# A change to a kernel

A Trainium2 kernel in raw Bass. Each change is traced through the code before it is run; then its result is given, and at the end why.

## The inputs

The reference program's inputs, by name, type and shape:

~~~text
L0_attn_x: float32 [2, 2048, 256]
L0_attn_Wq: float32 [256, 256]
L0_attn_Wk: float32 [256, 256]
L0_attn_Wv: float32 [256, 256]
L0_attn_Wo: float32 [256, 256]
L0_ffn_rhs: float32 [256, 256]
~~~

## The kernel

This version passes the check below. Parts that the changes do not touch are left out, as marked.

~~~python
from contextlib import ExitStack
import concourse.bass as bass
from concourse import mybir
ALU = mybir.AluOpType
ACT = mybir.ActivationFunctionType
AX = mybir.AxisListType
F32 = mybir.dt.float32
BF16 = mybir.dt.bfloat16
P = 128
HEADS = 16
LN_EPS = 1e-5
INT8_MAX = 127.0
TINY = 1e-12
NEG = -1.0e30
ROUND = 1.5 * 2.0 ** 23
HG = 4
CH = 512
TPC = CH // P
# ... lines 19 to 22 left out
MAX_SLOTS = 2
PAIR = 2
def at_least(eng, sem, value):
    if not isinstance(value, int) or value > 0:
        eng.wait_ge(sem, value)
# ... lines 28 to 34 left out
def build(nc, x, wq, wk, wv, wo, ffn, out):
    B, T, D = x.shape
    DH = D // HEADS
    SCALE = float(DH) ** -0.5
    GROUPS = B * HEADS // HG
    CHUNKS = T // CH
    TILES = T // P
    HALVES = D // P
    GR = HG * DH
# ... lines 44 to 46 left out
    STEPS = [(c, kb) for c in range(CHUNKS) for kb in range(TPC * (c + 1))]
    NS = len(STEPS)
    FIRST = [STEPS.index((c, 0)) for c in range(CHUNKS)]
    LAST = [FIRST[c] + TPC * (c + 1) - 1 for c in range(CHUNKS)]
    ITEMS = [(i, b, min(CH, P * (i + 1) - CH * b), h)
             for i in range(TILES) for b in range(i // TPC + 1) for h in range(HG // PAIR)]
    NI = len(ITEMS)
    ITEM_COLS = [PAIR * w for _, _, w, _ in ITEMS]
# ... lines 55 to 58 left out
    OWN = 8
    AHEAD = NI - OWN
    EARLY = [c for c in range(CHUNKS) if LAST_ITEM[c] < AHEAD]
    LATE = [c for c in range(CHUNKS) if LAST_ITEM[c] >= AHEAD]
    KIND = ["steady"] * (GROUPS - 2) + ["full", "last"]
    STREAM = dict(
        steady=[(0, n) for n in range(AHEAD, NI)] + [(1, n) for n in range(AHEAD)],
        full=[(0, n) for n in range(AHEAD, NI)] + [(1, n) for n in range(NI)],
        last=[])
    ENDS = B * CHUNKS
    HALF = CH // 2
# ... lines 70 to 85 stand in the diff
                    amax=at["norm"] + 2 * at["gap"], lscale=at["norm"] + 3 * at["gap"], qscale=at["norm"] + 4 * at["gap"],
                    round=at["norm"] + 5 * at["gap"], stats2_0=at["mean2"], stats2_1=at["mean2"] + at["gap"],
                    aggr2=at["mean2"] + 2 * at["gap"], norm2_0=at["norm2"], norm2_1=at["norm2"] + at["gap"])
    SOON_DUE = [dict(steps_of(mean=3, norm=8, mean2=25, norm2=29, gap=1), project0=0, project1=1, rstd1=7, to_int=14, turn=15,
                     product=17, residual2=18, rstd2=28, store=31),
                dict(steps_of(mean=14, norm=19, mean2=31, norm2=35, gap=1), project0=2, project1=3, rstd1=18, to_int=25, turn=26,
# ... lines 92 to 105 stand in the diff
    QW = P // QUADS
    LAG = 2
    LOAD, READ, READ_FROM = 256, 2.5, 340
    PE_END = dict(project0=2048, project1=2048, product=1024, turn=800)
    DVE_END = dict(residual=1650, stats1_0=1000, stats1_1=1000, aggr1=850, norm1_0=1060, norm1_1=1060, amax=1630, lscale=850,
                   qscale=1700, round=1060, stats2_0=1000, stats2_1=1000, aggr2=850, norm2_0=1060, norm2_1=1060)
    def quota(stream, g):
        made = lambda m: PAIR * (max(ITEM_COLS[m] // PAIR, LOAD) + (LOAD if ITEMS[m][1] == ITEMS[m][0] // TPC else 0))
        read = lambda m: READ_FROM + READ * ITEM_COLS[m]
        work = lambda k, parts: sum(cost * len(soon_due(NS * g + k, part)) for part, cost in parts.items())
        def place(pace, early):
            at, done, free, seen, n, out = 0, 0, [0] * MAX_SLOTS, 0, 0, []
            for k, (c, kb) in enumerate(STEPS):
                out.append([])
                for j in range(HG):
                    at += max(CH - skip(c, kb), LOAD)
                    if n < len(stream) and free[n % MAX_SLOTS] <= at + early and seen * pace <= at:
                        at = max(at, free[n % MAX_SLOTS]) + made(stream[n][1])
                        done = max(done, at) + read(stream[n][1])
# ... lines 125 to 129 left out
                done = max(done, at if work(k, DVE_END) else 0) + work(k, DVE_END)
# ... lines 131 to 135 left out
        place = STREAM[KIND[g]].index((on, LAST_ITEM[c]))
        return min(NS - 1, min(k for k in range(NS) if QUOTA[g][k][-1] > place) + 1)
    TURNS = [[(turn_after(g, 0, c), 0, c) for c in LATE] + [(turn_after(g, 1, c), 1, c) for c in EARLY]
             for g in range(GROUPS - 1)] + [[(1 + n, 0, c) for n, c in enumerate(LATE)]]
    for turns in TURNS:
        assert all(k + 3 < FIRST[c] for k, on, c in turns if not on) and turns == sorted(turns, key=lambda t: t[0])
    STACKS_AT = [0, 1, 8, 16]
# ... lines 143 to 156 stand in the diff
    BANKS = 3
    def bank_order():
        order = [("first",)]
        for g in range(GROUPS):
            for k in range(NS):
                order += [("score", g, k, j) for j in range(HG)]
                for part in ("product", "turn", "project0", "project1"):
# ... lines 164 to 166 left out
    USE = bank_order()
    score_use = lambda g, k, j: USE["score", g, k, j]
    maxima_use = lambda g, c: USE.get(("maxima", g, c), 0)
    bank_of = lambda use: use % BANKS
# ... lines 171 to 179 left out
    with ExitStack() as ctx:
        sb = lambda name, shape, dt: ctx.enter_context(nc.sbuf_tensor(name, shape, dt))
        sem = lambda name: ctx.enter_context(nc.semaphore(name))
        ps_max = ctx.enter_context(nc.psum_tensor("ps_max", [P, PAIR * MAX_SLOTS, CH], F32))
        ps_score = ctx.enter_context(nc.psum_tensor("ps_score", [P, BANKS, CH], F32))
        ps_acc = ctx.enter_context(nc.psum_tensor("ps_acc", [P, CH], F32))
        ident = sb("ident", [P, P], F32)
# ... lines 187 to 189 left out
        wT = sb("wT", [P, 4, HALVES, D], F32)
        ffn_q = sb("ffn_q", [P, HALVES, D], BF16)
# ... lines 192 to 206 left out
        accS = sb("accS", [P, 2, CH], F32)
        EYE = 2 * DH
        V_words = V[:, :, :, :].rearrange("p g t r -> p (g t r)")
        end_words = sb("end_slots", [P, 6 * TPC * D], F32)
        W = TPC * D
# ... lines 212 to 241 left out
        made = sem("constants_set")
        room = [(end_words[:, :], 6), (V_words, 6)]
        pieces_of_room = [(buf, n * W) for buf, size in room for n in range(size)]
        slot = lambda m, n, shape, dt, off=0: words(pieces_of_room[SLOT[m] * 3 + n][0],
                                                    pieces_of_room[SLOT[m] * 3 + n][1] + off, shape, dt)
        o_in = lambda m: slot(m, 0, (HALVES, CH), F32)
        inv_in = lambda m: slot(m, 1, (HALVES, CH), F32)
        work = lambda m: slot(m, 2, (TPC, D), F32)
        hid = lambda m: slot(m, 1, (TPC, D), F32)
        hq = lambda m: slot(m, 0, (TPC, D), BF16)
# ... lines 252 to 266 stand in the diff
        stats = sb("stats", [P, SLOTS, 2, TPC, 6], F32)
        moments = sb("moments", [P, SLOTS, 2, TPC, 2], F32)
        var_eps = sb("var_eps", [P, SLOTS, 2, TPC], F32)
        rstd = sb("rstd", [P, SLOTS, 2, TPC], F32)
        minus_half = sb("minus_half", [P, TPH], F32)
        amax3 = sb("amax3", [P, SLOTS, TPC], F32)
        lscale = sb("lscale", [P, SLOTS, TPC], F32)
        linv = sb("linv", [P, SLOTS, TPC], F32)
        slot_sems = lambda name: [sem(f"{name}{n}") for n in range(SLOTS)]
        e_sums, e_back = slot_sems("sums_in"), slot_sems("inverses_out")
        e_in, e_x, e_out = slot_sems("outputs_in"), slot_sems("tokens_in"), slot_sems("results_out")
        e_rec = sem("sums_inverted")
        e_on = sem("outputs_normalised")
        e_y = sem("projected")
        e_res = sem("residual_added")
# ... lines 282 to 286 left out
        e_hq = sem("integers")
        e_turn = sem("integers_turned")
        e_take = sem("turned_copied")
        e_prod = sem("product_in_psum")
        e_scaled = sem("product_scaled")
        e_res2 = sem("second_residual")
        e_half = sem("half_set")
# ... lines 294 to 299 stand in the diff
        s_set = sem("ones_set")
        s_vg = sem("values_in")
        s_low = sem("block_maxima_set")
        s_piece = sem("max_buffer_written")
        s_reduced = sem("max_buffer_read")
        s_comb = sem("head_maxima")
        s_st = sem("score_bank_written")
        s_exp = sem("score_bank_read")
        s_pv = sem("steps_done")
        s_accS = sem("acc_copied")
        s_masked = sem("diagonals_masked")
        s_ost = [sem(f"heads_stored{n}") for n in range(2)]
        s_ms = sem("max_split")
        SL = 16 * len(Q_TERMS)
        OST = 16 * (HG + 1)
        SPLIT = 4
# ... lines 316 to 321 left out
        with nc.Block() as block:
            @block.sync
            def _(sp):
                def load_stack(q, p, c, stack, src, terms, done):
                    for t, a in enumerate(terms):
                        sp.dma_start(stack[DH * t:DH * t + DH, p, c, :, :],
                                     src[a, bass.ds((2 * q + p) * GR, GR), c * CH:c * CH + CH]
                                     .rearrange("(j d) n -> d j n", d=DH)).then_inc(done, 16)
# ... lines 330 to 332 left out
                def load_max_rows(g, p, c):
                    sp.wait_ge(s_ms, splits(g, c))
# ... lines 335 to 337 left out
                def store_heads(g, c):
                    sp.wait_ge(s_accS, CHUNKS * g + c + 1)
                    for j in range(HG):
                        sp.dma_start(heads_out[bass.ds(g * GR + j * DH, DH), c * CH:c * CH + CH],
                                     accS[EYE * j:EYE * j + DH, c % 2, :]).then_inc(s_ost[c % 2], 16)
                    sp.dma_start(row_sums[c, bass.ds(g * HG, HG), :],
                                 accS[DH:P:EYE, c % 2, :]).then_inc(s_ost[c % 2], 16)
                def group(g):
                    q, p = divmod(g, 2)
                    nq, np_ = divmod(g + 1, 2)
                    if g:
                        sp.wait_ge(s_st, score_use(g, 0, 0))
                    for k in range(NS):
                        for at, on, c in TURNS[g]:
# ... lines 352 to 358 stand in the diff
                        if k in STACKS_AT and 0 < g < GROUPS - 1:
                            load_stacks(nq, np_, STACKS_AT.index(k))
                        end_parts(NS * g + k)
                def end_parts(k):
                    for m in chunks_due(k, "sums_in"):
                        sums_in(m)
                    for m in chunks_due(k, "sums_back"):
                        sums_back(m)
                    for m in chunks_due(k, "load"):
                        load(m)
                    for e in due(k, "store"):
                        store_result(e)
# ... lines 371 to 375 left out
                def store_parts(n):
                    b, c = divmod(n, CHUNKS)
                    for u in range(QK_UNITS):
                        sp.wait_ge(part3, QK_UNITS * n + u + 1)
# ... lines 380 to 382 left out
                for n, w in enumerate((wq, wk, wv, wo, ffn)):
                    sp.dma_start(w_nat[:, n], w.rearrange("(h p) m -> p h m", p=P)).then_inc(w_in[n], 16)
# ... lines 385 to 387 left out
                for n in range(XCHUNKS):
# ... lines 389 to 394 left out
                    if n < CHUNKS:
                        sp.wait_ge(stored[n % 2], 16 * QK_UNITS * (n // 2 + 1))
# ... lines 397 to 399 left out
                sp.wait_ge(e_wo_set, 2)
                for j in range(HG):
                    r = P - GR + j * DH
                    sp.dma_start(wo_last[EYE * j:EYE * j + DH, :], wT[r:r + DH, 3, HALVES - 1, :]).then_inc(e_wo, 16)
                for n in range(2):
                    sp.wait_ge(stored[n], 16 * QK_UNITS * XCHUNKS // 2)
                place = lambda m: (m // CHUNKS, m % CHUNKS * CH)
# ... lines 407 to 413 stand in the diff
                        r, n = b * HEADS + h * (HEADS // HALVES), half_rows(m, h)
                        sp.dma_start(inv_in(m)[0:n, h, :], row_inv[m % CHUNKS, r:r + n // DH, :].unsqueeze(1)
                                     .broadcast_to([n // DH, DH, CH])).then_inc(e_in[SLOT[m]], 16)
                        sp.dma_start(o_in(m)[0:n, h, :], heads_out[r * DH:r * DH + n, t0:t0 + CH])\
                            .then_inc(e_in[SLOT[m]], 16)
                    sp.dma_start(work(m), x[b, t0:t0 + CH, :].rearrange("(t p) d -> p t d", p=P))\
                        .then_inc(e_x[SLOT[m]], 16)
                def sums_of(rows, m):
# ... lines 422 to 428 stand in the diff
                def sums_back(m):
                    sp.wait_ge(e_rec, 2 * (m + 1))
                    sp.dma_start(sums_of(row_inv, m), sums[0:sum_rows(m), SLOT[m], :]).then_inc(e_back[SLOT[m]], 16)
                def store_result(e):
                    m, s = divmod(e, 2)
                    b, t0 = place(m)
                    sp.wait_ge(e_norm[1], TPH * (e + 1))
                    sp.dma_start(out[b, t0 + s * HALF:t0 + s * HALF + HALF, :].rearrange("(t p) d -> p t d", p=P),
                                 half_of(work(m), s)).then_inc(e_out[SLOT[m]], 16)
                for g in range(GROUPS):
                    group(g)
# ... lines 440 to 446 stand in the diff
            def _(pe):
                def turn_x(n, h):
                    if h == 0:
                        pe.wait_ge(x_in[n % 2], 16 * (n // 2 + 1))
                        at_least(pe, x_copied_1, n)
                    else:
                        pe.wait_ge(x_copied_0, n + 1)
# ... lines 454 to 506 left out
                def front():
# ... lines 508 to 513 left out
                    done = 0
                    for n in range(XCHUNKS):
                        for u in range(UNITS_X):
# ... lines 517 to 531 left out
                            done = FRONT_QUOTA[n][u]
                        if n == FRONT_TURN:
                            turn_first_maxima()
                def product(bank, w, stack, moving, quads=True, stop=True):
# ... lines 536 to 559 left out
                def turn_maxima(g, c):
                    pe.wait_ge(s_comb, event(g, c) + 1)
                    use = maxima_use(g, c)
# ... lines 563 to 565 left out
                def values(g, k):
                    c, kb = STEPS[k]
                    s = skip(c, kb)
                    pe.wait_ge(s_exp, score_use(g, k, HG - 1) + 1)
# ... lines 570 to 573 left out
                    if kb == TPC * c:
                        pe.wait_ge(s_vg, CHUNKS * g + c + 1)
# ... lines 576 to 579 left out
                def group(g):
# ... lines 581 to 583 left out
                    for k, (c, kb) in enumerate(STEPS):
# ... lines 585 to 589 left out
                        for j in range(HG):
                            use = score_use(g, k, j)
                            at_least(pe, s_exp, use - BANKS + 1)
                            product(ps_score[:, bank_of(use), :], CH - s, KS[:, p, kb // TPC, j, kb % TPC * P:kb % TPC * P + P],
                                    QS[0:KROWS, p, c, j, s:CH]).then_inc(s_st, 1)
# ... lines 595 to 608 left out
                                turn_maxima(g + on, tc)
                def soon_parts(k):
                    for e in soon_due(k, "product"):
                        m, s = divmod(e, 2)
                        use = USE["product", e]
                        pe.wait_ge(s_exp, max(USE["turn", e] + 1, use - BANKS + 1))
                        for t in range(TPH):
# ... lines 616 to 622 stand in the diff
                        use = USE["turn", e]
                        pe.wait_ge(e_hq, e + 1)
                        pe.wait_ge(s_exp, use - BANKS + 1)
                        for t in range(TPH):
                            for h in range(HALVES):
                                y = pe.transpose(ps_score[:, bank_of(use), :].bitcast(BF16)
                                                 [:, h * HALF + t * P:h * HALF + t * P + P],
                                                 half_of(hq(m), s)[:, t, h * P:h * P + P], ident_b[:, :])
                        y.then_inc(s_st, 1)
                    for t in range(TPH):
                        for e in soon_due(k, f"project{t}"):
                            m, s = divmod(e, 2)
                            use, at = USE[f"project{t}", e], s * HALF + t * P
# ... lines 636 to 646 stand in the diff
                        m, s = divmod(e, 2)
                        pe.wait_ge(e_take, late(e) + 1)
                        at_least(pe, e_scaled, TPH * late(e))
# ... lines 650 to 656 stand in the diff
                        pe.wait_ge(e_hq, e + 1)
                        at_least(pe, e_take, late(e))
                        for t in range(TPH):
                            for h in range(HALVES):
# ... lines 661 to 719 stand in the diff
                    act.wait_ge(x_turned, 2 * n + h + 1)
                    if h == 0:
                        at_least(act, v_proj, 2 * (n - 1))
                    act.copy(xT[:, n % 2, h, :], ps_acc[:, :]).then_inc((x_copied_0, x_copied_1)[h], 1)
                def first_part(n, u):
                    q = QK_UNITS * n + u
                    act.wait_ge(proj, q + 1)
                    if u == 0:
                        at_least(act, stored[n % 2], 16 * QK_UNITS * (n // 2))
                    act.copy(parts[:, n % 2, u, 0, :], ps_score[:, u % 3, :]).then_inc(part1, 1)
# ... lines 730 to 740 left out
                def take_first_maxima():
                    act.wait_ge(s_st, 1)
                    act.mul(neg_max[:, 0:len(EARLY), :],
                            ps_score[0:NM, 0, 0:len(EARLY) * P].rearrange("p (c n) -> p c n", n=P), -1.0).then_inc(s_exp, 1)
# ... lines 745 to 755 left out
                                copy_x(n + 1, u // 2)
                        if n == FRONT_TURN:
                            take_first_maxima()
                def take_maxima(g, c):
                    use = maxima_use(g, c)
                    act.wait_ge(s_st, use + 1)
                    at_least(act, s_ms, splits(g - 1, c))
# ... lines 763 to 769 stand in the diff
                        w = CH - skip(c, kb)
                        for j in range(HG):
                            use = score_use(g, k, j)
                            act.wait_ge(s_st, use + 1)
                            if j == 0:
                                at_least(act, s_pv, NS * g + k - 3)
                            act.activation(PR[:, k % 4, j, 0:w], ps_score[:, bank_of(use), 0:w], ACT.Exp,
                                           scale=SCALE).then_inc(s_exp, 1)
# ... lines 778 to 784 left out
                def soon_parts(k):
                    for e in soon_due(k, "product"):
                        m, s = divmod(e, 2)
                        use = USE["product", e]
                        act.wait_ge(s_st, use + 1)
                        for t in range(TPH):
                            at = s * TPH + t
                            y = act.activation(work(m)[:, at, :], ps_score[:, bank_of(use), t * D:t * D + D], ACT.Identity,
                                               scale=lscale[:, SLOT[m], at:at + 1])
                        y.then_inc(s_exp, 1)
                    for e in soon_due(k, "turn"):
                        m, s = divmod(e, 2)
                        use = USE["turn", e]
                        act.wait_ge(s_st, use + 1)
# ... lines 799 to 801 left out
                    for t in range(TPH):
                        for e in soon_due(k, f"project{t}"):
                            m, s = divmod(e, 2)
                            use = USE[f"project{t}", e]
                            act.wait_ge(s_st, use + 1)
                            act.copy(half_of(hid(m), s)[:, t, :], ps_score[:, bank_of(use), 0:D]).then_inc(s_exp, 1)
                def end_parts(k):
                    for e in late_due(k, "take"):
                        m, s = divmod(e, 2)
                        act.wait_ge(e_turn, late(e) + 1)
                        act.copy(hqT(m)[:, :, s * HALF:s * HALF + HALF],
                                 ps_max[:, 2, :].bitcast(BF16)[:, 0:HALVES * HALF].rearrange("p (h n) -> p h n", h=HALVES))\
                            .then_inc(e_take, 1)
                    for e in due(k, "to_int"):
                        m, s = divmod(e, 2)
                        act.wait_ge(e_q, QSTEPS * (e + 1))
                        if e < SOON_HALVES:
                            act.wait_ge(s_st, USE["project1", 2 * m + 1] + 1)
                        else:
                            act.wait_ge(e_y, TPH * late(2 * m + 2))
                        act.activation(half_of(hq(m), s), half_of(work(m), s), ACT.Copy, bias=-ROUND).then_inc(e_hq, 1)
# ... lines 823 to 830 left out
            def _(dve):
# ... lines 832 to 834 left out
                def item(g, n, before=0):
                    i, b, w, h = ITEMS[n]
                    use, slot_at = item_use(g, n), n % MAX_SLOTS * PAIR
# ... lines 838 to 882 left out
                def front():
# ... lines 884 to 887 left out
                    done = 0
                    for n in range(XCHUNKS):
                        for u in range(UNITS_X):
                            for m in range(done, FRONT_QUOTA[n][u]):
                                item(0, m)
                            done = FRONT_QUOTA[n][u]
# ... lines 894 to 909 left out
                def invert_sums(m):
                    z = SLOT[m]
                    dve.wait_ge(e_sums[z], 16 * (nth(m)))
                    rows = sums[0:sum_rows(m), z, :]
                    dve.tensor_scalar(rows, rows, TINY, None, ALU.max).then_inc(e_rec, 1)
                    dve.wait_ge(e_rec, 2 * m + 1)
                    dve.reciprocal(rows, rows).then_inc(e_rec, 1)
# ... lines 917 to 924 left out
                def stats_of(src, e, which, t):
                    at = e % 2 * TPH + t
                    dve.bn_stats(stats[:, SLOT[e // 2], which, at, :], src[:, at, :]).then_inc(e_stat[which], 1)
                def moments_of(e, which):
                    z = SLOT[e // 2]
                    dve.wait_ge(e_stat[which], TPH * (e + 1))
                    for t in range(e % 2 * TPH, e % 2 * TPH + TPH):
                        dve.bn_aggr(moments[:, z, which, t, :], stats[:, z, which, t, :]).then_inc(e_mom[which], 1)
                def norm(dst, src, e, which, t):
                    z, at = SLOT[e // 2], e % 2 * TPH + t
                    dve.wait_ge(e_rstd[which], 2 * (e + 1))
                    dve.tensor_scalar(dst[:, at, :], src[:, at, :], moments[:, z, which, at, 0:1], rstd[:, z, which, at:at + 1],
                                      ALU.subtract, ALU.mult).then_inc(e_norm[which], 1)
                rows_of = lambda e: slice(e % 2 * TPH, e % 2 * TPH + TPH)
                def largest(e):
                    m, s = divmod(e, 2)
                    dve.wait_ge(e_norm[0], TPH * (e + 1))
                    dve.tensor_reduce(amax3[:, SLOT[m], rows_of(e)], half_of(hid(m), s), AX.X, ALU.max,
                                      apply_absolute_value=True).then_inc(e_q, 1)
                def scales(e):
                    z, rows = SLOT[e // 2], rows_of(e)
# ... lines 946 to 949 left out
                    dve.reciprocal(linv[:, z, rows], lscale[:, z, rows]).then_inc(e_q, 1)
                def scaled(e):
                    m = e // 2
                    dve.wait_ge(e_q, QSTEPS * e + 3)
                    for t in range(e % 2 * TPH, e % 2 * TPH + TPH):
                        dve.tensor_scalar(work(m)[:, t, :], hid(m)[:, t, :], linv[:, SLOT[m], t:t + 1], INT8_MAX,
                                          ALU.mult, ALU.min).then_inc(e_q, 1)
                def rounded(e):
                    m, s = divmod(e, 2)
# ... lines 959 to 978 stand in the diff
                    for t in range(TPH):
                        for e in due(k, f"stats2_{t}"):
                            dve.wait_ge(e_res2, e + 1)
                            stats_of(hid(e // 2), e, 1, t)
                    for e in due(k, "aggr2"):
                        moments_of(e, 1)
                    for e in late_due(k, "scale"):
                        m, s = divmod(e, 2)
                        dve.wait_ge(e_prod, late(e) + 1)
                        for t in range(TPH):
                            at = s * TPH + t
                            dve.scalar_tensor_tensor(out=work(m)[:, at, :], in0=ps_max[:, 3, t * D:t * D + D],
                                                     scalar=lscale[:, SLOT[m], at:at + 1], in1=ffn_scale[:, :],
                                                     op0=ALU.mult, op1=ALU.mult).then_inc(e_scaled, 1)
# ... lines 993 to 1003 left out
                    for e in due(k, "residual"):
                        m, s = divmod(e, 2)
                        if s == 0:
                            dve.wait_ge(e_x[SLOT[m]], 16 * nth(m))
                        if e < SOON_HALVES:
                            dve.wait_ge(s_exp, USE["project1", e] + 1)
                            y = half_of(hid(m), s)
                        else:
                            dve.wait_ge(e_y, TPH * (late(e) + 1))
                            y = ps_max[:, s, :].rearrange("p (t d) -> p t d", d=D)
                        dve.tensor_tensor(half_of(work(m), s), y, half_of(work(m), s), ALU.add).then_inc(e_res, 1)
                    for t in range(TPH):
                        for e in due(k, f"stats1_{t}"):
                            dve.wait_ge(e_res, e + 1)
# ... lines 1018 to 1023 stand in the diff
                    end_parts(k)
            @block.gpsimd
            def _(pool):
                def constants():
                    pool.memset(ident[:, :], 0.0).then_inc(made, 1)
                    pool.memset(ones[:, :], 1.0).then_inc(made, 1)
                    pool.memset(mask_q[:, :], 0.0).then_inc(made, 1)
                    pool.wait_ge(made, 3)
                    pool.affine_select(out=ident[:, :], in_=ident[:, :], compare_op=ALU.not_equal, fill=1.0,
                                       base=0, pattern=[[-1, P]], channel_multiplier=1).then_inc(made, 1)
                    pool.wait_ge(made, 4)
                    pool.tensor_copy(ident_b[:, :], ident[:, :]).then_inc(ready, 1)
# ... lines 1036 to 1042 left out
                def values_in(g, r):
                    pool.tensor_copy(VG[:, TPC * r:TPC * r + TPC, :, 0:DH],
                                     V[:, bass.ds(g, 1), TPC * r:TPC * r + TPC, :]
                                     .rearrange("p g t (j d) -> p (g t) j d", d=DH)).then_inc(s_vg, 1)
                def mask(g, k):
                    pool.wait_ge(s_exp, score_use(g, k, HG - 1) + 1)
                    block = PR[:, k % 4, :, 0:P]
                    pool.affine_select(out=block, in_=block, compare_op=ALU.is_ge, fill=0.0, base=0,
                                       pattern=[[0, HG], [1, P]], channel_multiplier=-1).then_inc(s_masked, 1)
                def split_maxima(g, c, use, n=1):
                    done = splits(g, c) - SPLIT
                    at_least(pool, s_mrow[c], 16 * PARTS * g)
                    pool.wait_ge(s_exp, use + 1)
                    pool.tensor_copy(max_parts[:, c:c + n, 0, :], neg_max[:, c:c + n, :]).then_inc(s_ms, 1)
                    pool.wait_ge(s_ms, done + 1)
                    pool.tensor_tensor(max_rest[:, c:c + n, :], neg_max[:, c:c + n, :], max_parts[:, c:c + n, 0, :],
                                       ALU.subtract).then_inc(s_ms, 1)
                    pool.wait_ge(s_ms, done + 2)
                    pool.tensor_copy(max_parts[:, c:c + n, 1, :], max_rest[:, c:c + n, :]).then_inc(s_ms, 1)
                    pool.wait_ge(s_ms, done + 3)
# ... lines 1063 to 1079 left out
                def rstds(e, which):
                    z, rows = SLOT[e // 2], slice(e % 2 * TPH, e % 2 * TPH + TPH)
# ... lines 1082 to 1087 left out
                def end_parts(k):
                    for e in due(k, "rstd2"):
                        rstds(e, 1)
                    for e in due(k, "residual2"):
                        m, s = divmod(e, 2)
                        if e < SOON_HALVES:
                            pool.wait_ge(s_exp, USE["product", e] + 1)
                            for t in range(s * TPH, s * TPH + TPH):
                                pool.tensor_tensor(work(m)[:, t, :], work(m)[:, t, :], ffn_scale[:, :], ALU.mult)\
                                    .then_inc(e_wide, 1)
                            pool.wait_ge(e_wide, TPH * (e + 1))
                        else:
                            pool.wait_ge(e_scaled, TPH * (late(e) + 1))
                        pool.tensor_tensor(half_of(hid(m), s), half_of(work(m), s), half_of(hid(m), s), ALU.add)\
                            .then_inc(e_res2, 1)
                    for e in due(k, "rstd1"):
                        rstds(e, 0)
                    for m in chunks_due(k, "outputs"):
                        z = SLOT[m]
                        pool.wait_ge(e_in[z], 2 * 16 * HALVES * (nth(m)))
                        for h in range(HALVES):
                            rows = o_in(m)[0:half_rows(m, h), h, :]
                            pool.tensor_tensor(rows, rows, inv_in(m)[0:half_rows(m, h), h, :], ALU.mult).then_inc(e_on, 1)
# ... lines 1111 to 1151 left out
~~~

## The check

Each version is built for the chip and then run in the instruction-level simulator with its race detector on. The run must end, and the outputs must be finite and agree with the reference within bounds. A version can fail by a data race, a semaphore race, a deadlock, NaN or inf, wrong values, a read of memory that it has not written, or a refusal by the build. The simulator fills memory that was never written with NaN and refuses most reads of bytes that still belong to an earlier tile. The race detector takes semaphore waits and drains, with what follows from them, as order. Queue order serves between TensorE's matmuls and transposes, except in the row-tile case below; on another engine it does not order a compute instruction's write after an earlier compute instruction's read, whatever the distance. It also counts as data races, when nothing orders them, two engines on one PSUM bank and 32-partition quadrant, reads included; two matmuls from different row tiles of one tiling mode into one bank and quadrant; and two Pool instructions in which different Q7 cores both read or both write the same 16 partitions, the cores being counted from each operand's start partition. A wait on an engine's compute instruction covers its earlier compute instructions. Most reads of SBUF or PSUM bytes last written under another tensor's name are refused, padding included.

## Change 1, to the kernel above

~~~diff
--- before.py
+++ after.py
@@ -70,16 +70,19 @@
     TPH = HALF // P
     SOON = 3
     SOON_HALVES = 2 * SOON
-    SLOT = [0, 1, 0, 1, 2, 3, 0, 2]
+    SLOT = [0, 1, 0, 1, 2, 3, 0, 1]
     SLOTS = 4
     ALL = GROUPS * NS
     LAST_GROUP = (GROUPS - 1) * NS
     SOON_START = [NS * (GROUPS // B - 1 + m) + 26 for m in range(SOON)]
-    CHUNK_START = SOON_START + [LAST_GROUP + k for k in (2, 15, 24, 35, 38)]
-    HALF_START = [at for at in SOON_START for s in range(2)] + \
-        [LAST_GROUP + k for k in (2, 5, 15, 17, 24, 26, 35, 37)] + [ALL + 1, ALL + 2]
-    SOON_CHUNK_DUE = dict(sums_in=-17, sums_back=-14, load=-7, outputs=-2)
-    CHUNK_DUE = dict(sums_in=-9, sums_back=-7, load=-6, outputs=-2)
+    JOINED = range(CHUNKS, ENDS)
+    COPIED = [LAST_GROUP + FIRST[c] + 1 for c in range(1, CHUNKS)] + [ALL - 1]
+    HALF_START = [at for at in SOON_START for s in range(2)] + [LAST_GROUP, LAST_GROUP + 2] + \
+        [at for k in COPIED[:-1] for at in (k + 2, k + 4)] + [ALL + 1, ALL + 2]
+    soon_chunk = lambda at: dict(sums_in=at - 17, sums_back=at - 14, load=at - 7, outputs=at - 2)
+    CHUNK_DUE = [soon_chunk(at) for at in SOON_START] + [
+        {part: LAST_GROUP + k for part, k in zip(("sums_in", "sums_back", "load", "outputs"), at)}
+        for at in ((-16, -13, -11, -4), (-14, -11, -6, 1), (-13, -9, 2, 8), (-8, -4, 6, 14), (5, 9, 21, 29))]
     def steps_of(**at):
         return dict(residual=at["mean"], stats1_0=at["mean"] + at["gap"], stats1_1=at["mean"] + 2 * at["gap"],
                     aggr1=at["mean"] + 3 * at["gap"], norm1_0=at["norm"], norm1_1=at["norm"] + at["gap"],
@@ -92,14 +95,17 @@
                      product=28, residual2=29, rstd2=34, store=37)]
     LATE_DUE = dict(steps_of(mean=2, norm=4, mean2=11, norm2=13, gap=0), project0=0, project1=1, rstd1=3, to_int=6, turn=7,
                     take=7, product=8, scale=9, residual2=10, rstd2=12, store=14)
-    LAST_DUE = dict(steps_of(mean=1, norm=3, mean2=10, norm2=12, gap=0), rstd1=2, to_int=5, turn=6, take=6, product=7, scale=8,
-                    residual2=9, rstd2=11, store=13)
-    DUE = [SOON_DUE[e % 2] if e < SOON_HALVES else LATE_DUE if e < 2 * ENDS - 2 else LAST_DUE for e in range(2 * ENDS)]
+    JOIN_DUE = dict(LATE_DUE, spread=0, normalise=0, project0=1, project1=1)
+    LAST_DUE = dict(LATE_DUE, spread=0, normalise=0, project0=-2, project1=-2, finish=1)
+    DUE = [SOON_DUE[e % 2] if e < SOON_HALVES else LATE_DUE if e // 2 not in JOINED else JOIN_DUE if e < 2 * ENDS - 2
+           else LAST_DUE for e in range(2 * ENDS)]
     DONE_AT = max(HALF_START[e] + max(DUE[e].values()) for e in range(2 * ENDS))
     def due(k, part):
         return [e for e in range(2 * ENDS) if part in DUE[e] and HALF_START[e] + DUE[e][part] == k]
     def chunks_due(k, part):
-        return [m for m in range(ENDS) if CHUNK_START[m] + (SOON_CHUNK_DUE if m < SOON else CHUNK_DUE)[part] == k]
+        return [m for m in range(ENDS) if CHUNK_DUE[m][part] == k]
+    def joins_due(k):
+        return [m for m in JOINED if HALF_START[2 * m] - 1 == k]
     soon_due = lambda k, part: [e for e in due(k, part) if e < SOON_HALVES]
     late_due = lambda k, part: [e for e in due(k, part) if e >= SOON_HALVES]
     QUADS = 4
@@ -143,14 +149,17 @@
     XCHUNKS = B * CHUNKS
     UNITS_X, QK_UNITS = 6, 4
     FRONT_TURN = XCHUNKS - 2
+    STACK_LAG = 2
     FRONT_QUOTA, n, seen = [], 0, 0
     for m in range(XCHUNKS):
         FRONT_QUOTA.append([])
         for u in range(UNITS_X):
+            made = 0
             share = max(0, UNITS_X * m + u + 1 - MIX_FROM) / (UNITS_X * XCHUNKS - MIX_FROM)
-            while n < AHEAD and seen < sum(ITEM_COLS[:AHEAD]) * share:
+            while n < AHEAD and seen < sum(ITEM_COLS[:AHEAD]) * share and made < 3 \
+                    and ITEMS[n][0] // TPC + STACK_LAG <= m:
                 seen += ITEM_COLS[n]
-                n += 1
+                n, made = n + 1, made + 1
             FRONT_QUOTA[m].append(n)
     assert FRONT_QUOTA[-1][-1] == AHEAD
     RESTS = 3
@@ -252,15 +261,17 @@
         hqT = lambda m: slot(m, 0, (HALVES, CH), BF16, W // 2)
         spread = sb("spread", [P, P], F32)
         wo_last = sb("wo_last", [P, D], F32)
-        inv_last = sb("inv_last", [P, CH], F32)
+        last_sums = sb("last_sums", [P, TPC, HG], F32)
         e_wo = sem("wo_last_in")
         e_wo_set = sem("last_constants")
-        e_spread = sem("sums_spread")
+        e_token = sem("sums_by_token")
+        e_spread = sem("inverses_spread")
         e_last = sem("last_outputs_normalised")
+        groups_under = lambda m: -(-(SLOT[m] - 1) * 3 * W // (TILES * GR))
         nth = lambda m: SLOT[:m + 1].count(SLOT[m])
         half_of = lambda tiles, s: tiles[:, s * TPH:s * TPH + TPH, :]
         NSUM = HEADS * CH // P
-        heads_in = lambda m: HEADS - HG * (m == ENDS - 1)
+        heads_in = lambda m: HEADS - HG * (m in JOINED)
         sum_rows = lambda m: heads_in(m) * CH // NSUM
         half_rows = lambda m, h: min(P, heads_in(m) * DH - h * P)
         sums = sb("sums", [P, SLOTS, NSUM], F32)
@@ -294,6 +305,11 @@
         e_wide = sem("product_times_weights_scale")
         QSTEPS = 3 + TPH + 1
         late = lambda e: e - SOON_HALVES
+        LAST_STEPS = 4
+        joined = lambda m: m - JOINED[0]
+        banks_of = lambda m: ps_score if m == ENDS - 1 else ps_max
+        token_bank = lambda m: banks_of(m)[:, 0, 0:TPC * HG]
+        spread_bank = lambda m, s: banks_of(m)[:, s, 0:HALF]
         s_qs = [[sem(f"q_stack{p}_in{c}") for c in range(CHUNKS)] for p in range(2)]
         s_ks = [[sem(f"k_stack{p}_in{c}") for c in range(CHUNKS)] for p in range(2)]
         s_mrow = [sem(f"max_rows_in{c}") for c in range(CHUNKS)]
@@ -352,7 +368,7 @@
                             if k == min(at + 2, NS - 1):
                                 load_max_rows(g + on, np_ if on else p, c)
                         for c in range(1, CHUNKS):
-                            if k == FIRST[c] + 2:
+                            if k == FIRST[c] + 2 and g < GROUPS - 1:
                                 store_heads(g, c - 1)
                         if k == 1 and g:
                             store_heads(g - 1, CHUNKS - 1)
@@ -407,7 +423,7 @@
                 def load(m):
                     b, t0 = place(m)
                     if SLOT[m] >= 2:
-                        sp.wait_ge(s_vg, CHUNKS * GROUPS)
+                        sp.wait_ge(s_vg, CHUNKS * groups_under(m))
                     at_least(sp, e_out[SLOT[m]], 2 * 16 * (nth(m) - 1))
                     sp.wait_ge(e_back[SLOT[m]], 16 * nth(m))
                     for h in range(HALVES):
@@ -422,7 +438,7 @@
                     b, c = divmod(m, CHUNKS)
                     return rows[c, b * HEADS:b * HEADS + heads_in(m), :].rearrange("h (a n) -> (h a) n", n=NSUM)
                 def sums_in(m):
-                    done = GROUPS // B * (m // CHUNKS + 1) - (m == ENDS - 1)
+                    done = GROUPS // B * (m // CHUNKS + 1) - (m in JOINED)
                     sp.wait_ge(s_ost[m % CHUNKS % 2], OST * (CHUNKS // 2 * (done - 1) + m % CHUNKS // 2 + 1))
                     at_least(sp, e_back[SLOT[m]], 16 * (nth(m) - 1))
                     sp.dma_start(sums[0:sum_rows(m), SLOT[m], :], sums_of(row_sums, m)).then_inc(e_sums[SLOT[m]], 16)
@@ -440,7 +456,7 @@
                 for k in range(ALL, DONE_AT + 1):
                     end_parts(k)
                 for n in range(2):
-                    sp.wait_ge(s_ost[n], OST * (CHUNKS * GROUPS // 2 - n))
+                    sp.wait_ge(s_ost[n], OST * CHUNKS * (GROUPS - 1) // 2)
                 for n in range(SLOTS):
                     sp.wait_ge(e_out[n], 2 * 16 * SLOT.count(n))
             @block.tensor
@@ -616,7 +632,7 @@
                             at = s * HALF + t * P
                             for h in range(HALVES):
                                 y = tiled(ps_score[:, bank_of(use), t * D:t * D + D], hqT(m)[:, h, at:at + P], ffn_q[:, h, :],
-                                          h)
+                                          h == 0, h == HALVES - 1)
                         y.then_inc(s_st, 1)
                     for e in soon_due(k, "turn"):
                         m, s = divmod(e, 2)
@@ -636,11 +652,11 @@
                             pe.wait_ge(e_on, HALVES * (m + 1))
                             pe.wait_ge(s_exp, use - BANKS + 1)
                             for h in range(HALVES):
-                                y = tiled(ps_score[:, bank_of(use), 0:D], o_in(m)[:, h, at:at + P], wT[:, 3, h, :], h)
+                                y = tiled(ps_score[:, bank_of(use), 0:D], o_in(m)[:, h, at:at + P], wT[:, 3, h, :], h == 0, h == HALVES - 1)
                             y.then_inc(s_st, 1)
-                def tiled(out, stack, moving, h):
+                def tiled(out, stack, moving, start, stop):
                     for r in range(0, P, QW):
-                        y = pe.matmul(out[r:r + QW], stack[:, r:r + QW], moving, start=h == 0, stop=h == HALVES - 1)
+                        y = pe.matmul(out[r:r + QW], stack[:, r:r + QW], moving, start=start, stop=stop)
                     return y
                 def end_parts(k):
                     for e in late_due(k, "product"):
@@ -650,7 +666,8 @@
                         for t in range(TPH):
                             for h in range(HALVES):
                                 at = s * HALF + t * P
-                                y = tiled(ps_max[:, 3, t * D:t * D + D], hqT(m)[:, h, at:at + P], ffn_q[:, h, :], h)
+                                y = tiled(ps_max[:, 3, t * D:t * D + D], hqT(m)[:, h, at:at + P], ffn_q[:, h, :], h == 0,
+                                          h == HALVES - 1)
                         y.then_inc(e_prod, 1)
                     for e in late_due(k, "turn"):
                         m, s = divmod(e, 2)
@@ -661,59 +678,79 @@
                                 y = pe.transpose(ps_max[:, 2, :].bitcast(BF16)[:, h * HALF + t * P:h * HALF + t * P + P],
                                                  half_of(hq(m), s)[:, t, h * P:h * P + P], ident_b[:, :])
                         y.then_inc(e_turn, 1)
+                    for m in joins_due(k):
+                        token_sums(m)
+                    for e in due(k, "spread"):
+                        spread_inverses(e)
+                    for e in due(k, "finish"):
+                        finish_projection(e)
                 def project(k, t):
                     for e in late_due(k, f"project{t}"):
                         m, s = divmod(e, 2)
-                        if m == ENDS - 1:
-                            continue
                         if t == 0:
                             pe.wait_ge(e_on, HALVES * (m + 1))
                             pe.wait_ge(s_reduced, NI * GROUPS)
                             pe.wait_ge(e_res, e - 1)
+                            if e == 2 * JOINED[0]:
+                                pe.wait_ge(e_wo, 16 * HG)
+                            if m in JOINED and m < ENDS - 1:
+                                pe.wait_ge(e_last, LAST_STEPS * joined(m) + 3 + s)
+                        at = s * HALF + t * P
+                        rows = ps_max[:, s, t * D:t * D + D]
                         for h in range(HALVES):
-                            at = s * HALF + t * P
-                            y = tiled(ps_max[:, s, t * D:t * D + D], o_in(m)[:, h, at:at + P], wT[:, 3, h, :], h)
-                        y.then_inc(e_y, 1)
-                def project_last():
-                    m = ENDS - 1
-                    pe.wait_ge(e_on, HALVES * (m + 1))
-                    pe.wait_ge(e_res, 2 * m)
-                    for s in range(2):
-                        for t in range(TPH):
-                            for h in range(HALVES):
-                                at, n = s * HALF + t * P, half_rows(m, h)
-                                pe.matmul(ps_max[:, s, t * D:t * D + D], o_in(m)[0:n, h, at:at + P],
-                                          wT[0:n, 3, h, :], start=t == 0 and h == 0, stop=False)
-                def spread_sums():
-                    pe.wait_ge(e_wo_set, 3)
-                    pe.wait_ge(s_accS, CHUNKS * GROUPS)
-                    for s in range(2):
-                        pe.matmul(ps_score[:, s, 0:HALF], spread[:, :], accS[:, (CHUNKS - 1) % 2, s * HALF:s * HALF + HALF],
-                                  start=True, stop=True).then_inc(e_spread, 1)
-                def finish_projection(s):
-                    pe.wait_ge(e_last, 3 * (s + 1))
-                    if s == 0:
-                        pe.wait_ge(e_wo, 16 * HG)
+                            n = half_rows(m, h)
+                            if m == ENDS - 1:
+                                pe.matmul(rows, o_in(m)[0:n, h, at:at + P], wT[0:n, 3, h, :], start=t == 0 and h == 0,
+                                          stop=False)
+                            else:
+                                y = tiled(rows, o_in(m)[0:n, h, at:at + P], wT[0:n, 3, h, :], h == 0,
+                                          h == HALVES - 1 and m not in JOINED)
+                        if m in JOINED and m < ENDS - 1:
+                            y = tiled(rows, accS[:, m % 2, at:at + P], wo_last[:, :], False, True)
+                        if m < ENDS - 1:
+                            y.then_inc(e_y, 1)
+                def token_sums(m):
+                    if m == JOINED[0]:
+                        pe.wait_ge(e_wo_set, 3)
+                    if m < ENDS - 1:
+                        pe.wait_ge(e_res, 2 * m - 1)
+                    pe.wait_ge(s_accS, CHUNKS * (GROUPS - 1) + m % CHUNKS + 1)
+                    for t in range(TPC):
+                        y = pe.matmul(token_bank(m)[:, t * HG:t * HG + HG], accS[:, m % 2, t * P:t * P + P], spread[:, 0:P:EYE],
+                                      start=True, stop=True)
+                    y.then_inc(e_token, 1)
+                def spread_inverses(e):
+                    m, s = divmod(e, 2)
+                    pe.wait_ge(e_last, LAST_STEPS * joined(m) + 2)
+                    if m < ENDS - 1:
+                        pe.wait_ge(e_res, e - 1)
+                    for t in range(TPH):
+                        for j in range(HG):
+                            y = pe.matmul(spread_bank(m, s)[j * EYE:j * EYE + EYE, t * P:t * P + P],
+                                          last_sums[:, s * TPH + t, j:j + 1].broadcast_to([P, EYE]), ident[:, :],
+                                          start=True, stop=True)
+                    y.then_inc(e_spread, 1)
+                def finish_projection(e):
+                    m, s = divmod(e, 2)
+                    pe.wait_ge(e_last, LAST_STEPS * joined(m) + 3 + s)
                     for t in range(TPH):
                         at = s * HALF + t * P
-                        pe.matmul(ps_max[:, s, t * D:t * D + D], accS[:, (CHUNKS - 1) % 2, at:at + P],
+                        pe.matmul(ps_max[:, s, t * D:t * D + D], accS[:, m % 2, at:at + P],
                                   wo_last[:, :], start=False, stop=t == TPH - 1).then_inc(e_y, 1)
                 front()
-                pe.wait_ge(s_set, 1 + 2 * CHUNKS)
+                pe.wait_ge(s_set, 1 + CHUNKS)
                 pe.wait_ge(rest1, QK_UNITS * XCHUNKS)
                 pe.wait_ge(v_copied, 2 * XCHUNKS)
                 for g in range(GROUPS):
+                    if g == 1:
+                        pe.wait_ge(s_set, 1 + 2 * CHUNKS)
                     group(g)
-                project_last()
                 for k in range(NS - LAG, NS):
                     values(GROUPS - 1, k)
-                spread_sums()
                 for k in range(ALL, DONE_AT + 1):
-                    end_parts(k)
-                    if 0 <= k - ALL - 1 < 2:
-                        finish_projection(k - ALL - 1)
                     for t in range(TPH):
                         project(k, t)
+                    end_parts(k)
             @block.scalar
             def _(act):
                 def copy_x(n, h):
@@ -763,7 +800,10 @@
                     act.mul(neg_max[:, c, :], ps_score[0:NM, bank_of(use), 0:P], -1.0).then_inc(s_exp, 1)
                 def copy_acc(g, c):
                     act.wait_ge(s_pv, NS * g + LAST[c] + 1)
-                    at_least(act, s_ost[c % 2], OST * (CHUNKS // 2 * g + c // 2))
+                    if g < GROUPS - 1 or c < 2:
+                        at_least(act, s_ost[c % 2], OST * (CHUNKS // 2 * g + c // 2))
+                    else:
+                        act.wait_ge(e_y, TPH * late(2 * (JOINED[c - 2] + 1)))
                     act.copy(accS[:, c % 2, :], ps_acc[:, :]).then_inc(s_accS, 1)
                 def group(g):
                     for k, (c, kb) in enumerate(STEPS):
@@ -959,20 +999,23 @@
                     dve.wait_ge(e_q, QSTEPS * e + 3 + TPH)
                     dve.tensor_scalar(half_of(work(m), s), half_of(work(m), s), -INT8_MAX, ROUND, ALU.max, ALU.add)\
                         .then_inc(e_q, 1)
-                def normalise_last(s):
+                def invert_last(m):
+                    dve.wait_ge(e_token, joined(m) + 1)
+                    rows = last_sums[:, :, :].rearrange("p t j -> p (t j)")
+                    dve.tensor_scalar(rows, token_bank(m), TINY, None, ALU.max).then_inc(e_last, 1)
+                    dve.wait_ge(e_last, LAST_STEPS * joined(m) + 1)
+                    dve.reciprocal(rows, rows).then_inc(e_last, 1)
+                def normalise_last(e):
+                    m, s = divmod(e, 2)
                     cols = slice(s * HALF, s * HALF + HALF)
-                    dve.wait_ge(e_spread, s + 1)
-                    dve.tensor_scalar(inv_last[:, cols], ps_score[:, s, 0:HALF], TINY, None, ALU.max).then_inc(e_last, 1)
-                    dve.wait_ge(e_last, 3 * s + 1)
-                    dve.reciprocal(inv_last[:, cols], inv_last[:, cols]).then_inc(e_last, 1)
-                    dve.wait_ge(e_last, 3 * s + 2)
-                    dve.tensor_tensor(accS[:, (CHUNKS - 1) % 2, cols], accS[:, (CHUNKS - 1) % 2, cols], inv_last[:, cols],
-                                      ALU.mult).then_inc(e_last, 1)
+                    dve.wait_ge(e_spread, 2 * joined(m) + s + 1)
+                    dve.tensor_tensor(accS[:, m % 2, cols], accS[:, m % 2, cols], spread_bank(m, s), ALU.mult)\
+                        .then_inc(e_last, 1)
                 def end_parts(k):
-                    for m in chunks_due(k, "sums_back"):
-                        invert_sums(m)
-                    if 0 <= k - ALL < 2:
-                        normalise_last(k - ALL)
+                    for e in due(k, "normalise"):
+                        normalise_last(e)
+                    for m in joins_due(k):
+                        invert_last(m)
                     for t in range(TPH):
                         for e in due(k, f"norm2_{t}"):
                             norm(work(e // 2), hid(e // 2), e, 1, t)
@@ -1018,6 +1061,8 @@
                             stats_of(work(e // 2), e, 0, t)
                     for e in due(k, "aggr1"):
                         moments_of(e, 0)
+                    for m in chunks_due(k, "sums_back"):
+                        invert_sums(m)
                 for g in range(GROUPS):
                     group(g)
                 for k in range(ALL, DONE_AT + 1):
~~~

### Trace

1. Hunks in order.
 - Schedule: `SLOT[7]` 2→1; new `JOINED`, `COPIED`, `HALF_START`, `CHUNK_DUE`.
 - Due tables: `JOIN_DUE`, `LAST_DUE`, `joins_due`.
 - Front: `FRONT_QUOTA` gains a cap of 3 items per unit and `STACK_LAG`.
 - Buffers: `inv_last` goes; `last_sums` [P,4,4], `e_token`, `groups_under` come; `heads_in` covers all joined chunks; views `token_bank`, `spread_bank`.
 - SP: group 7 no longer stored; the `s_vg` wait, `sums_in` counts and final `s_ost` wait change.
 - PE: `tiled` takes start/stop; `token_sums`, `spread_inverses`, `finish_projection(e)` and a new `project`; the `s_set` wait is split; the tail order changes.
 - ACT: `copy_acc` waits on `e_y` for the last two chunks.
 - DVE: `invert_last`, `normalise_last(e)`; `invert_sums` moves to the end of `end_parts`.

2. Numbers. Eight `SLOT` entries and GR of 64 fit B=2, T=2048, D=256: CHUNKS=4, GROUPS=8, NS=40, FIRST=[0,4,12,24], LAST_GROUP=280, ALL=320, JOINED=4..7. `COPIED` = 285, 293, 305, 319. `HALF_START` for e=6..15 is 280, 282, 287, 289, 295, 297, 307, 309, 321, 322: with the six soon ones, 16 entries. Joins fall at 286, 294, 306, 320.

3. Front quota. NI=80, AHEAD=72. Is `assert FRONT_QUOTA[-1][-1] == AHEAD` still met under three per unit? Chunk classes hold 8, 16, 24 and 24 items and open at m=2, 3, 4, 5; the last three m alone allow 54. A small `MIX_FROM` meets it; a value beyond 24 could not. That constant is left out, so this stays open. Both printed and unseen front loops read the same quota, and items only move later relative to stack loads.

4. Chunk order. `sums_back` falls at 132, 172, 212, 267, 269, 271, 276, 289: increasing, as `e_rec` with `2 * m + 1` needs. `outputs` falls at 276, 281, 288, 294, 309 for m=3..7, increasing, so `e_on >= 2*(m+1)` keeps its meaning.

5. `sums_in(4)` at 266 waits `s_ost[0]` for 13·OST, while SP issues `store_heads(6, 2)` at that same k=26. Can the 14th store's increments fill the 13th's count? That store waits `s_accS` from `copy_acc(6,2)`, which waited `OST * (2*6+1)` = 13·OST. The 13th had fully landed. The m=7 wait (14·OST on `s_ost[1]`) at 285 follows `store_heads(6, 3)` at 281. The final wait, OST·4·7//2 = 14·OST, equals the stores of groups 0..6.

6. Slots. m=7 now follows m=3 in slot 1. `load(7)` at 301 waits `e_out[1]` for 2·16·2 = 64, i.e. both stores of m=1 and of m=3 (294, 296). The final wait counts three uses. For V, a group takes TILES·GR = 1024 words; slot 2 covers 3072 words, `groups_under`=3; slot 3 ends at 6144, giving 6. `s_vg` of 12 and 24 then cover the Pool copies of exactly those groups. V's declaration is left out, but six W-word pieces fit it only as 4-byte words.

7. First join, m=4 at 286. `token_sums` writes ps_max bank 0; the last reader is residual 6, and `e_res >= 7` covers it. It waits `s_accS` 29, copy (7,0). `spread[:, 0:P:EYE]` is [128,4], and lhsT is accS [128,128], so out is tokens by heads. DVE then clamps and inverts `last_sums` under `e_token >= 1`, with the self wait `e_last >= 1` between. The reciprocal is thus ordered after the clamp.

8. `spread_inverses(8)` at 287 waits `e_last >= 2`, so DVE has finished with bank 0, and `e_res >= 7`. Each matmul has a stationary [128,32] broadcast and a moving `ident`: out[i,n] = inverse of token n, on 32 partitions at 32j. The output is 128 columns per t, inside one bank. `normalise_last(8)` waits `e_spread >= 1`; one PSUM input beside an SBUF one is legal for VectorE. `project(288)` waits `e_last >= 3`, so it cannot overwrite bank 0 under that read.

9. Half 1: `spread_inverses(9)` waits `e_res >= 8` (residual 7, bank 1), `normalise_last(9)` waits `e_spread` 2, and the projection of half 9 waits `e_last` 4. For m=5 the token write at 294 waits `e_res >= 9`, spread 10 waits 9, spread 11 waits 10. Is `last_sums` rewritten under PE's reads? `invert_last(5)` waits `e_token >= 2`, which comes after spread 9 on PE; the Trainium skill's tensor-engine page says matmuls complete in program order.

10. Accumulation. For m=4..6 each t runs h=0 with start, h=1 (64 rows), then accS with `start=False`, all before t=1 starts. The PSUM page says a first matmul clears bits of the whole bank on its quadrants; t=0 is finished then, and its data stays. For m=7 only `t == 0 and h == 0` starts; t=1 overwrites on clear bits, and `finish_projection` adds. Its token and spread work is in ps_score, so no start hits ps_max banks 0 or 1 between 319 and 323.
 Row counts: `half_rows(m, 1)` = 64, heads 8..11; `wo_last` carries heads 12..15. Nothing counts twice. The 64-row matmuls start at row 0, as do the 128-row ones; whether the builder has a limit on 64×32 tiles is not printed, while row and column tiling compose.

11. `copy_acc(7,2)` waits `e_y >= 2*late(10)` = 8: m=3 and m=4, four each. `copy_acc(7,3)` waits 12. These increments follow the accS matmuls, which follow DVE's accS writes. Chunks 0 and 1 wait `s_ost` 14·OST for the group 6 DMA reads. PE emits project 9 at 290, before the step-305 copy, so no cycle forms.

12. ps_score for m=7: `token_sums(7)` waits `s_accS >= 32`, which follows every exponential on ACT, so ACT is off those banks. Spread 14 follows `e_last >= 14`. Counts: normalise gives 15 and 16; `finish_projection` waits 15 and 16; `e_y` ends at 20, matching `to_int`'s `TPH * late(16)`.

13. Tail order. At 320 project 15 (`e_res >= 14`, residual 13 at 311), then tokens; 321 spread 14; 322 spread 15, finish 14; 323 finish 15. DVE normalises at 321 and 322, residuals at 323 and 324. Every wait points backwards in this table. Removed waits: `e_wo` moved to e==8, `e_wo_set` to the first join; both precede first use.

14. `s_set` split. Group 0 starts after 1+CHUNKS increments, group 1 after all. This is right if the p=0 stacks are set first by one queue; the setters are left out. The diff's own second wait guards p=1.

15. Space: `inv_last` frees 2048 bytes per partition, `last_sums` adds 64. One semaphore is added. No remaining use of `inv_last` or `project_last` is printed.

16. Forecast: no printed line leads to a failure. The riskiest new access is spread and project writing ps_max bank 0 under DVE's reads, closed by `LAST_STEPS * joined(m) + 2` and `+ 3 + s`. The remaining doubt lies in `MIX_FROM` and the setters of `s_set`, both unseen. The version is expected to pass.

Verdict before the run: it passes the check (chance of passing: 76 in 100).

### Result

The version passed the check. It also gave the right result on a Trainium2 chip.

## Why change 1 passed

A near version failed with a data race:

~~~text
PsumBankConflict: PSUM bank conflict (core 0): PE WRITE(ps_max) and the earlier DVE READ(ps_max) both use PSUM bank 2, partitions 0-31, and nothing orders them: the earlier instruction is DVE instruction #872 and engine PE is only synchronized with DVE instructions through #867.
[cut]
~~~

From that version to this one (the hunks that bear on the fault; 4 others are left out):

~~~diff
--- before.py
+++ after.py
@@ -96,6 +96,8 @@
     LATE_DUE = dict(steps_of(mean=2, norm=4, mean2=11, norm2=13, gap=0), project0=0, project1=1, rstd1=3, to_int=6, turn=7,
                     take=7, product=8, scale=9, residual2=10, rstd2=12, store=14)
-    JOIN_DUE = dict(LATE_DUE, project0=-2, project1=-2, spread=0, normalise=0, finish=1)
-    DUE = [SOON_DUE[e % 2] if e < SOON_HALVES else JOIN_DUE if e // 2 in JOINED else LATE_DUE for e in range(2 * ENDS)]
+    JOIN_DUE = dict(LATE_DUE, spread=0, normalise=0, project0=1, project1=1)
+    LAST_DUE = dict(LATE_DUE, spread=0, normalise=0, project0=-2, project1=-2, finish=1)
+    DUE = [SOON_DUE[e % 2] if e < SOON_HALVES else LATE_DUE if e // 2 not in JOINED else JOIN_DUE if e < 2 * ENDS - 2
+           else LAST_DUE for e in range(2 * ENDS)]
     DONE_AT = max(HALF_START[e] + max(DUE[e].values()) for e in range(2 * ENDS))
     def due(k, part):
@@ -306,6 +308,7 @@
         LAST_STEPS = 4
         joined = lambda m: m - JOINED[0]
-        token_bank = ps_max[:, 2, HALF:HALF + TPC * HG]
-        spread_bank = lambda m, s: ps_score[:, s, 0:HALF] if m == ENDS - 1 else ps_max[:, 2, HALF:CH]
+        banks_of = lambda m: ps_score if m == ENDS - 1 else ps_max
+        token_bank = lambda m: banks_of(m)[:, 0, 0:TPC * HG]
+        spread_bank = lambda m, s: banks_of(m)[:, s, 0:HALF]
         s_qs = [[sem(f"q_stack{p}_in{c}") for c in range(CHUNKS)] for p in range(2)]
         s_ks = [[sem(f"k_stack{p}_in{c}") for c in range(CHUNKS)] for p in range(2)]
@@ -688,26 +692,37 @@
                             pe.wait_ge(s_reduced, NI * GROUPS)
                             pe.wait_ge(e_res, e - 1)
+                            if e == 2 * JOINED[0]:
+                                pe.wait_ge(e_wo, 16 * HG)
+                            if m in JOINED and m < ENDS - 1:
+                                pe.wait_ge(e_last, LAST_STEPS * joined(m) + 3 + s)
                         at = s * HALF + t * P
-                        if m in JOINED:
-                            for h in range(HALVES):
-                                n = half_rows(m, h)
-                                pe.matmul(ps_max[:, s, t * D:t * D + D], o_in(m)[0:n, h, at:at + P], wT[0:n, 3, h, :],
-                                          start=t == 0 and h == 0, stop=False)
-                            continue
+                        rows = ps_max[:, s, t * D:t * D + D]
                         for h in range(HALVES):
-                            y = tiled(ps_max[:, s, t * D:t * D + D], o_in(m)[:, h, at:at + P], wT[:, 3, h, :], h)
-                        y.then_inc(e_y, 1)
+                            n = half_rows(m, h)
+                            if m == ENDS - 1:
+                                pe.matmul(rows, o_in(m)[0:n, h, at:at + P], wT[0:n, 3, h, :], start=t == 0 and h == 0,
+                                          stop=False)
+                            else:
+                                y = tiled(rows, o_in(m)[0:n, h, at:at + P], wT[0:n, 3, h, :], h == 0,
+                                          h == HALVES - 1 and m not in JOINED)
+                        if m in JOINED and m < ENDS - 1:
+                            y = tiled(rows, accS[:, m % 2, at:at + P], wo_last[:, :], False, True)
+                        if m < ENDS - 1:
+                            y.then_inc(e_y, 1)
                 def token_sums(m):
                     if m == JOINED[0]:
                         pe.wait_ge(e_wo_set, 3)
-                    at_least(pe, e_last, LAST_STEPS * joined(m))
+                    if m < ENDS - 1:
+                        pe.wait_ge(e_res, 2 * m - 1)
                     pe.wait_ge(s_accS, CHUNKS * (GROUPS - 1) + m % CHUNKS + 1)
                     for t in range(TPC):
-                        y = pe.matmul(token_bank[:, t * HG:t * HG + HG], accS[:, m % 2, t * P:t * P + P], spread[:, 0:P:EYE],
+                        y = pe.matmul(token_bank(m)[:, t * HG:t * HG + HG], accS[:, m % 2, t * P:t * P + P], spread[:, 0:P:EYE],
                                       start=True, stop=True)
                     y.then_inc(e_token, 1)
                 def spread_inverses(e):
                     m, s = divmod(e, 2)
-                    pe.wait_ge(e_last, LAST_STEPS * joined(m) + 2 + (s if m < ENDS - 1 else 0))
+                    pe.wait_ge(e_last, LAST_STEPS * joined(m) + 2)
+                    if m < ENDS - 1:
+                        pe.wait_ge(e_res, e - 1)
                     for t in range(TPH):
                         for j in range(HG):
@@ -990,5 +1003,5 @@
                     dve.wait_ge(e_token, joined(m) + 1)
                     rows = last_sums[:, :, :].rearrange("p t j -> p (t j)")
-                    dve.tensor_scalar(rows, token_bank, TINY, None, ALU.max).then_inc(e_last, 1)
+                    dve.tensor_scalar(rows, token_bank(m), TINY, None, ALU.max).then_inc(e_last, 1)
                     dve.wait_ge(e_last, LAST_STEPS * joined(m) + 1)
                     dve.reciprocal(rows, rows).then_inc(e_last, 1)
~~~

The easiest place to break was the PSUM bank shared by the token sums, the spread inverses and other late work. The near version put `token_bank` and the non-final `spread_bank` in `ps_max[:, 2, HALF:...]`, the other half of the bank that `turn` writes. `turn` waits `e_hq` and `at_least(pe, e_take, late(e))`; neither has to follow the latest `invert_last` or `normalise_last`. Different columns do not help: the message counts a bank and partitions 0-31, as the PSUM page does.

The pair is not named beyond DVE instruction #872. Likely it is `turn` of half 6 at 287 against the clamp of `invert_last(4)` at 286, since PE knew DVE only through #867. `turn` of half 9 at 296, emitted before `finish`, against `normalise_last(10)` at 295 has the same gap.

Now `banks_of(m)[:, 0, 0:TPC * HG]` and `banks_of(m)[:, s, 0:HALF]` use banks 0 and 1, of `ps_score` for the last chunk and otherwise of `ps_max`, where the PE writers wait on DVE: `pe.wait_ge(e_res, 2 * m - 1)`, `pe.wait_ge(e_res, e - 1)`, `LAST_STEPS * joined(m) + 2` and `+ 3 + s`. `JOIN_DUE` delays projection of the joined chunks before the last to 1, after the inverses leave the bank. Bank 2 keeps only PE's `turn` and ACT's copy, tied by `e_turn` and `e_take`, in the late stage.

The trace in hindsight. The forecast was right. Steps 7 to 9 decided it: they tie the joined chunks' token, spread and projection writes to banks 0 and 1 to the DVE reads, spelled out for m=4 and in part for m=5. No step said that bank 2 is free of DVE reads, which the near version broke.

Step 10 is false in "no start hits ps_max banks 0 or 1 between 319 and 323": projection of half 14 starts bank 0 at 319 and of half 15 bank 1 at 320. After 320 there is none, so its sums hold.

The pass settles step 3's doubt over `MIX_FROM`: the assertion held. It also settles step 10's doubt over the 64-row tiles, and in the check step 14's setters. Steps 3 and 14 rested on left-out lines, as did V's declaration in step 6.

To carry over. When small scratch results are moved into a PSUM bank that other work writes, list every writer of that whole bank and check that its waits follow the new readers; separate columns give no protection.
